# A change to a kernel

A Trainium2 kernel in raw Bass. Each change is traced through the code before it is run; then its result is given, and at the end why.

## The inputs

The reference program's inputs, by name, type and shape:

~~~text
x: float32 [1250, 512]
src: int32 [20000]
dst: int32 [20000]
L0_gnn_adj_norm_sp: float32 [1]
L0_gnn_W: float32 [512, 512]
L0_gnn_b: float32 [512]
L0_gnn_gamma: float32 [512]
L0_gnn_beta: float32 [512]
L0_ffn_router_w: float32 [512, 16]
L0_ffn_router_b: float32 [16]
L0_ffn_w1: float32 [16, 512, 256]
L0_ffn_b1: float32 [16, 256]
L0_ffn_w2: float32 [16, 256, 512]
L0_ffn_b2: float32 [16, 512]
L1_gnn_W_qkv: float32 [1536, 512]
L1_gnn_b_qkv: float32 [1536]
L1_gnn_W_ff: float32 [512, 512]
L1_gnn_b_ff: float32 [512]
L1_ffn_ln_scale: float32 [512]
L1_ffn_ln_bias: float32 [512]
L1_ffn_shared_in_w: float32 [2048, 512]
L1_ffn_shared_out_w: float32 [512, 1024]
L1_ffn_shared_out_b: float32 [512]
L1_ffn_expert_in_w: float32 [2048, 512]
L1_ffn_expert_out_weight: float32 [8, 512, 1024]
L1_ffn_expert_out_bias: float32 [8, 512]
L1_ffn_group_gate_w: float32 [2, 512]
L1_ffn_expert_gate_w: float32 [8, 512]
L1_ffn_group_bias: float32 [2]
L1_ffn_expert_bias: float32 [8]
~~~

## The kernel

This version passes the check below. Parts that the changes do not touch are left out, as marked.

~~~python
import numpy as np
import concourse.bass as bass
from concourse import mybir
from contextlib import ExitStack
F32 = mybir.dt.float32
F32R = mybir.dt.float32r
BF16 = mybir.dt.bfloat16
F16 = mybir.dt.float16
U16 = mybir.dt.uint16
I32 = mybir.dt.int32
ALU = mybir.AluOpType
ACT = mybir.ActivationFunctionType
AX = mybir.AxisListType
N = 1250
D = 512
# ... lines 16 to 20 left out
SPANS = [(0, 500), (500, 500), (1000, 250)]
# ... lines 22 to 25 left out
R1, H1 = 16, 256
TOP1 = 4
HEADS, DK = 8, 64
# ... lines 29 to 35 left out
def shared_memory(nc, *tiles):
    with ExitStack() as here:
        return [here.enter_context(nc.sbuf_tensor(n, s, t)) for n, s, t in tiles]
# ... lines 39 to 44 left out
def adjacency_stage(nc, k, d):
    ctx = ExitStack()
    sb = lambda n, s, t: ctx.enter_context(nc.sbuf_tensor(n, s, t))
    pb = lambda n, s, t: ctx.enter_context(nc.psum_tensor(n, s, t))
    sem = lambda n: nc.alloc_semaphore(name=n)
# ... lines 50 to 65 left out
        before = sb("before", [NT, NT], F32)
# ... lines 67 to 361 left out
class NextNorm:
# ... lines 363 to 377 left out
    def scalar(self, nc, k, act, between=None):
        for t in range(NT + 2):
            if between and t:
                between(t - 1)
            if t < NT:
                act.wait_ge(self.moments, t + 1)
                nc.scalar.activation(k.STD[:, t:t + 1], k.MV[:, t, 1:2], ACT.Sqrt, bias=k.EPSC[0:TP, 0:1]).then_inc(self.std, 1)
            if t >= 2:
                act.wait_ge(self.turned, t - 1)
                nc.scalar.activation(k.XT[:, :, (t - 2) * TP:(t - 1) * TP],
                                     self.banks[(t - 2) % len(self.banks)][:, 0:DC * TP].rearrange("p (c n) -> p c n", n=TP),
                                     ACT.Copy).then_inc(self.taken, 1)
# ... lines 390 to 403 left out
def graph_stage(nc, k, d):
    ctx = ExitStack()
    pb = lambda n, s, t: ctx.enter_context(nc.psum_tensor(n, s, t))
    sem = lambda n: nc.alloc_semaphore(name=n)
    with ctx:
        bank = [pb(f"gbank{i}", [128, 512], F32) for i in range(6)]
# ... lines 410 to 423 left out
        squared, std_done, gain, scaled, back_mm, added = sem("squared"), sem("std_done"), sem("gain"), sem("scaled"), sem("back_mm"), sem("added")
        nextnorm = NextNorm(sem, "m", bank[0:4])
        rows_stored, blank, blanked = sem("rows_stored"), sem("blank"), sem("blanked")
        BLANK = ctx.enter_context(nc.sbuf_tensor("BLANK", [128, D], F32))
        with nc.Block() as block:
            @block.sync
            def _(sp):
# ... lines 431 to 433 left out
                for part in (k.f_rows_in[:, 0:D], k.f_rows_in[:, D:H2], k.f_rows_out):
                    sp.dma_start(part.rearrange("(h p) c -> p h c", p=128),
                                 BLANK[:, :].unsqueeze(1).to_broadcast([128, part.shape[0] // 128, D])).then_inc(blanked, 16)
                for t in range(NT):
                    sp.wait_ge(nextnorm.rows, t + 1)
# ... lines 439 to 442 left out
            def _(dve):
                for t in range(NT + 1):
# ... lines 445 to 450 left out
                    if t:
                        dve.wait_ge(logged, t)
                        dve.wait_ge(unlinked, t)
                        nc.vector.tensor_tensor(k.NM[:, t - 1, :], k.NM[:, t - 1, :], LOGC[(t - 1) % 2][:, :],
                                                ALU.subtract).then_inc(mask_done, 1)
# ... lines 456 to 459 left out
                nc.vector.tensor_scalar(TOTAL[:, :], TOTAL[:, :], 1.0 / N, None, ALU.mult).then_inc(total_step, 1)
# ... lines 461 to 463 left out
                nc.vector.tensor_tensor(SHIFT[:, :], k.COLS[:, 0, :], SHIFT[:, :], ALU.subtract).then_inc(total_step, 1)
# ... lines 465 to 481 left out
            def _(act):
# ... lines 483 to 494 left out
                for n in range(3 * DC):
                    f, (c0, w) = n // 3, SPANS[n % 3]
                    act.wait_ge(z_mm, n + 1)
                    nc.scalar.activation(k.ZT[:, f, c0:c0 + w], bank[n % 6][:, 0:w], ACT.Identity, bias=SHIFT[:, f:f + 1]).then_inc(z_taken, 1)
# ... lines 499 to 504 left out
                nc.scalar.activation(VAR[:, :], VAR[:, :], ACT.Sqrt, bias=k.EPSC[:, 0:1], scale=1.0 / N).then_inc(std_done, 1)
                act.wait_ge(gain, 2)
                act.wait_ge(z_taken, 3 * DC)
                def scale(i, f):
                    c0, w = SPANS[i]
                    nc.scalar.activation(k.ZT[:, f, c0:c0 + w], k.ZT[:, f, c0:c0 + w], ACT.Identity, bias=k.COLS[:, 2, f:f + 1],
                                         scale=GAIN[:, f:f + 1]).then_inc(scaled, 1)
# ... lines 512 to 522 left out
            def _(pe):
# ... lines 524 to 551 left out
                def turn_back(t):
                    for i in range(t * TP // 500, (t * TP + TP - 1) // 500 + 1):
                        pe.wait_ge(scaled, DC * (i + 1))
# ... lines 555 to 559 left out
                def route(t):
                    pe.wait_ge(nextnorm.taken, t + 1)
# ... lines 562 to 582 left out
class Sorted:
    def __init__(self, nc, k, ctx, name, experts, top):
        sb = lambda n, s, t: ctx.enter_context(nc.sbuf_tensor(name + n, s, t))
        sem = lambda n: nc.alloc_semaphore(name=name + n)
# ... lines 587 to 631 left out
    def vector(self, nc, dve, places, totals):
# ... lines 633 to 643 left out
        chain(nc.vector.tensor_scalar(self.TAB[:, 0, :], self.TAB[:, 0, :], WHOLE, None, ALU.subtract))
# ... lines 645 to 649 left out
        for i, shift in enumerate((1, 2, 4, 8)):
# ... lines 651 to 676 left out
    def halves(self, engine, e):
        return engine.value_load(self.TABI[0:1, 0, bass.ds(e, 1)], min_val=1, max_val=(N + HALF_ROWS - 1) // HALF_ROWS)
    def base(self, engine, e):
        return engine.value_load(self.TABI[0:1, 1, bass.ds(e, 1)], min_val=0, max_val=halves_max(self.R, self.K) - 1)
    def total(self, engine):
        least = (N * self.K + HALF_ROWS - 1) // HALF_ROWS
        return engine.value_load(self.TABI[0:1, 2, self.R - 1:self.R], min_val=least, max_val=halves_max(self.R, self.K))
def mixture_stage(nc, k, d):
    ctx = ExitStack()
    sb = lambda n, s, t: ctx.enter_context(nc.sbuf_tensor(n, s, t))
    pb = lambda n, s, t: ctx.enter_context(nc.psum_tensor(n, s, t))
    sem = lambda n: nc.alloc_semaphore(name=n)
    HC = H1 // 128
    BACK = 6
# ... lines 691 to 696 stand in the diff
    rows_out = k.rows_out
    with ctx:
        W1 = [sb(f"W1_{p}", [128, DC, H1], F32) for p in range(2)]
        W2 = [sb(f"W2_{p}", [128, HC, D], F32) for p in range(2)]
        B1 = sb("B1", [128, HC, R1], F32)
        BIAS = sb("BIAS", [128, HC, HM], F32)
# ... lines 703 to 727 left out
        GT = sb("GT", [R1, N], F32)
        COL = sb("COL", [TP, 3, NT], F32)
        D1 = Sorted(nc, k, ctx, "m_", R1, TOP1)
        bank = [k.score[:, 512 * i:512 * (i + 1)] for i in range(3)] + [k.turn[:, 512 * i:512 * (i + 1)] for i in range(3)] + [k.message[:, :], k.ff[:, :]]
        ybank, tbank, hbank = bank[0:4], bank[4:6], bank[6:8]
        nextnorm = NextNorm(sem, "a", bank[3:5])
        w_ready = [sem(f"w_ready{p}") for p in range(2)]
# ... lines 735 to 746 left out
        def last_turn(engine, ahead=0):
            least, most = ((n - RING) // RING * RING - ahead for n in ((N * TOP1 + HALF_ROWS - 1) // HALF_ROWS, halves_max(R1, TOP1)))
            return engine.value_load(TURN_I[0:1, bass.ds(ahead // 2, 1)], min_val=least, max_val=most)
        with nc.Block() as block:
            @block.sync
            def _(sp):
                def load_weights(e, p):
                    sp.dma_start(W1[p][:, :, :], w1v[bass.ds(e, 1)].rearrange("o p c h -> p (o c) h")).then_inc(w_ready[p], 16)
                    sp.dma_start(W2[p][:, :, :], w2v[bass.ds(e, 1)].rearrange("o p c f -> p (o c) f")).then_inc(w_ready[p], 16)
# ... lines 756 to 766 left out
                sp.sem_inc(out_stored, 32)
# ... lines 768 to 779 left out
            def _(pool):
# ... lines 781 to 784 left out
                pool.wait_ge(k.bias_in, 48)
                pool.tensor_scalar(k.BQK[0:DK, :], k.BQK[0:DK, :], -SCALE, None, ALU.mult).then_inc(k.scaled, 1)
                pool.wait_ge(k.wqk_in[0], 16)
                pool.tensor_scalar(k.WQK[0][:, :, 0:DK], k.WQK[0][:, :, 0:DK], -SCALE, None, ALU.mult).then_inc(k.scaled, 1)
# ... lines 789 to 794 left out
                for i in range(RING):
                    pool.indirect_dma_start(SLOTS[:, i, :], None, k.rows[:, :],
                                            bass.IndirectOffsetOnAxis(WHO[:, i:i + 1], 0)).then_inc(row_in[i], 16)
                    if i:
                        pool.wait_ge(row_in[i - 1], 16)
                        pool.sem_inc(gathered, 1)
# ... lines 801 to 806 left out
                with pool.Fori(RING, turn, RING) as n:
                    for i in range(RING):
                        pool.wait_ge(current, n + i + 1)
                        pool.sem_inc(passed, 1)
                        pool.tensor_copy(NOW[:, i:i + 1], WHO[:, bass.ds(n + i, 1)]).then_inc(chosen, 1)
                        pool.wait_ge(chosen, n + i - RING + 2)
                        pool.sem_inc(passed, 1)
# ... lines 814 to 816 left out
                        pool.sem_inc(gathered, 1)
                pool.wait_ge(row_in[RING - 1], 4 * turn)
                pool.sem_inc(gathered, 1)
                pool.wait_ge(tail_in, 16 * LAST)
                pool.sem_inc(gathered, LAST + 2)
                pool.wait_ge(bias_added, NT)
                for r in range(TOP1):
                    pool.wait_ge(out_stored, 16 * stored[r] + 32)
                    pool.sem_inc(passed, 1)
                    for t in range(NT):
                        n = NT * r + t
                        if n >= BACK:
# ... lines 829 to 834 stand in the diff
                dve.wait_ge(numbered, 3)
                nc.vector.tensor_copy(COUNT[:, :], COUNT_I[:, :]).then_inc(numbered, 1)
                nc.vector.tensor_copy(TOKEN[:, :], TOKEN_I[:, :]).then_inc(numbered, 1)
                for e in range(R1):
# ... lines 839 to 850 left out
                nc.vector.tensor_tensor(LG[:, :, :], LG[:, :, :], COL[:, 0, :].unsqueeze(2).to_broadcast([TP, NT, R1]),
                                        ALU.subtract).then_inc(shifted, 1)
# ... lines 853 to 868 left out
                nc.vector.tensor_scalar(PLACE[:, 0, :], PLACE[:, 0, :], WHOLE, None, ALU.subtract).then_inc(settled, 1)
# ... lines 870 to 884 left out
                nc.vector.tensor_scalar(TURN[:, :], TURN[:, :], WHOLE, float(RING), ALU.subtract, ALU.mult).then_inc(settled, 1)
# ... lines 886 to 895 left out
                nc.vector.tensor_tensor(OWNER, BEGUN[:, :, 0:R1], BEGUN[:, :, 1:R1 + 1], ALU.subtract).then_inc(settled, 1)
# ... lines 897 to 911 left out
                for r in range(TOP1):
                    for t in range(NT):
# ... lines 914 to 916 left out
                            dve.wait_ge(back_added, n - NT + 1)
                        nc.vector.scalar_tensor_tensor(out=k.X[:, t, :], in0=RES[:, n % BACK, :], scalar=D1.WEIGHT[:, r, t:t + 1],
                                                       in1=k.X[:, t, :], op0=ALU.mult, op1=ALU.add).then_inc(back_added, 1)
                        if r == TOP1 - 1:
# ... lines 921 to 926 stand in the diff
                nc.scalar.activation(D1.GATE[:, :, :], LG[:, :, :], ACT.Exp).then_inc(exped, 1)
                for g, (t0, n) in enumerate(GROUPS):
                    act.wait_ge(gates_turned, g + 1)
                    nc.scalar.activation(GT[:, t0 * TP:(t0 + n) * TP], (hbank + ybank[3:4])[g][0:R1, 0:n * TP], ACT.Copy).then_inc(gates_copied, 1)
# ... lines 931 to 951 left out
                def half(g, rows, which):
                    for h in range(HC):
                        act.wait_ge(hid_mm, HC * g + h + 1)
                        nc.scalar.activation(HID[:, h, :], hbank[h][:, 0:HALF_ROWS], ACT.Relu,
                                             bias=BIAS[:, h, bass.ds(g, 1)]).then_inc(hid_done, 1)
# ... lines 957 to 961 left out
                act.sem_inc(y_copied, 1)
                act.sem_inc(current, RING)
                copy_current(0, SLOTS, slice(0, 1))
                copy_turned(0)
                copy_current(1, SLOTS, slice(1, 2))
                act.wait_ge(settled, OWNED_AT + 3 + 2 * HC)
                with act.Fori(0, ahead) as g:
# ... lines 969 to 975 stand in the diff
                pe.wait_ge(vstep, 11)
                for g, (t0, n) in enumerate(GROUPS):
                    for t in range(n):
                        last = nc.tensor.transpose((hbank + ybank[3:4])[g][0:R1, t * TP:(t + 1) * TP], D1.GATE[:, t0 + t, :], k.IDENT[0:TP, 0:TP])
                    last.then_inc(gates_turned, 1)
                pe.wait_ge(gates_copied, 3)
                def add_bias(t):
                    if 3 <= t < 7:
                        pe.wait_ge(bias_kept, t - 2)
                    bank = (hbank + ybank[0:1])[t % 3] if t < 7 else ybank[t - 6]
                    nc.tensor.matmul(bank[0:TP, :], GT[:, t * TP:(t + 1) * TP], k.B2[:, :], start=True, stop=True).then_inc(bias_mm, 1)
# ... lines 987 to 1004 left out
                with pe.Fori(0, R1 // 2) as u:
                    for p in range(2):
                        halves, base = D1.halves(pe, 2 * u + p), D1.base(pe, 2 * u + p)
                        with pe.Fori(base, base + halves) as g:
                            pe.wait_ge(w_ready[p], 32 * u + 32)
# ... lines 1010 to 1021 left out
                def project_first(t):
                    pe.wait_ge(nextnorm.taken, t + 1)
                    if t == 0:
                        pe.wait_ge(k.wv_in, 16)
                        pe.wait_ge(k.scaled, 2)
                    i = t // 4
                    for c in range(DC):
                        last = nc.tensor.matmul(bank[i][0:TP, 128 * (t % 4):128 * (t % 4 + 1)], k.XT[:, c, t * TP:(t + 1) * TP], k.WV[:, c, :],
                                                start=c == 0, stop=c == DC - 1)
                    if t in (3, 7, 9):
                        last.then_inc(k.v_mm, 1)
                        c0, w = SPANS[i]
                        for c in range(DC):
                            last = nc.tensor.matmul(bank[5 + i][:, 0:w], k.WQK[0][:, c, :], k.XT[:, c, c0:c0 + w], start=c == 0, stop=c == DC - 1)
                        last.then_inc(k.proj_mm, 1)
                nextnorm.tensor(nc, k, pe, project_first)
def load_projections(sp, k, d):
    sp.dma_start(k.BQK[:, :], d["qk_b"]).then_inc(k.bias_in, 16)
    sp.dma_start(k.BV[:, :], d["v_b"].rearrange("(a n) -> a n", a=1).to_broadcast([TP, D])).then_inc(k.bias_in, 16)
    sp.dma_start(k.BFF[:, :], d["ff_b"].rearrange("(a n) -> a n", a=1).to_broadcast([TP, D])).then_inc(k.bias_in, 16)
# ... lines 1042 to 1044 left out
def attention_stage(nc, k, d):
    ctx = ExitStack()
    sb = lambda n, s, t: ctx.enter_context(nc.sbuf_tensor(n, s, t))
    pb = lambda n, s, t: ctx.enter_context(nc.psum_tensor(n, s, t))
    sem = lambda n: nc.alloc_semaphore(name="t_" + n)
    UNITS = HEADS * NT
    UP, DOWN = slice(0, DK), slice(DK, 2 * DK)
# ... lines 1052 to 1055 left out
    LAST = HEADS * PLACE - 1 + OUT
    PREPARED = [LAST - 8, LAST - 7, LAST - 5, LAST - 3]
    def unit(s, stage):
        g, t = divmod(s - stage, PLACE)
# ... lines 1060 to 1068 stand in the diff
        PTL = [sb(f"PTL{p}", [TP, NT, 2 * TP], F32R) for p in range(2)]
        MTH = [sb(f"MTH{p}", [128, 2 * TP], F32R) for p in range(2)]
        MTL = [sb(f"MTL{p}", [128, 2 * TP], F32R) for p in range(2)]
        WFF = sb("WFF", [128, D], F32)
# ... lines 1073 to 1076 left out
        DEN = sb("DEN", [TP, UNITS], F32)
        score, turn, message, ff = k.score, k.turn, k.message, k.ff
        zeroed_scaled = sem("zeroed_scaled")
        bff_added = sem("bff_added")
# ... lines 1081 to 1087 stand in the diff
        den_step = sem("den_step")
        ff_mm, ff_scaled = sem("ff_mm"), sem("ff_scaled")
        out_added = [sem(f"out_added{p}") for p in range(2)]
        pt = lambda part, u, t0, n: part[u // 2 % 2][:, t0:t0 + n, TP * (u % 2):TP * (u % 2 + 1)]
        turn_tile = lambda t: turn[0:TP, 512 * (t // 4) + TP * (t % 4):512 * (t // 4) + TP * (t % 4 + 1)]
        def projected(g, i, half, w):
            bank = (turn[:, 1024:1536], message, ff)[i] if g == 0 else score[:, 512 * i:512 * (i + 1)]
            return bank[half, 0:w]
# ... lines 1096 to 1099 left out
        def pt_tiles(part, u, t0, n):
            nb = (n + 3) // 4
            return pt(part, u, t0, n).rearrange("p (b t) n -> p b t n", b=nb)
        with nc.Block() as block:
            @block.sync
            def _(sp):
                def load_ff(g):
                    for half in (UP, DOWN):
                        sp.dma_start(WFF[half, :], d["ff_w"][DK * g:DK * (g + 1), :]).then_inc(wff_in, 16)
                load_ff(0)
                for g in range(HEADS):
# ... lines 1111 to 1114 left out
                    if g + 2 < HEADS:
                        sp.wait_ge(proj_mm, 3 * g + 3)
# ... lines 1117 to 1120 left out
                sp.wait_ge(proj_mm, 3 * HEADS)
                for j, row in enumerate((d["ln_scale"], d["ln_bias"])):
# ... lines 1123 to 1126 left out
                for h in range(2):
                    if h:
                        sp.wait_ge(masked, UNITS - NT + 3)
                    for q in range(2):
                        c0 = H2 * q + 512 * h
# ... lines 1132 to 1138 stand in the diff
                        pool.wait_ge(out_added[u % 2], 16 * ((u - NT) // 2 + 1))
                    pool.dma_start(k.X[:, u % NT, :], OUTS[u % 2][:, :], accum_op=ALU.add).then_inc(out_added[u % 2], 16)
                for g in range(HEADS):
                    if g:
                        pool.wait_ge(k.wqk_in[g % 2], 16 * (g // 2 + 1))
                        pool.wait_ge(zeroed_scaled, g)
                        if g == 1:
                            pool.wait_ge(bff_added, NT)
                        pool.tensor_scalar(k.WQK[g % 2][:, :, UP], k.WQK[g % 2][:, :, UP], -SCALE, None, ALU.mult).then_inc(zeroed_scaled, 1)
                    if g == 0:
                        pool.wait_ge(zeroed_scaled, 1)
# ... lines 1150 to 1157 left out
            def _(dve):
                dve.wait_ge(k.bias_in, 48)
                dve.wait_ge(k.scaled, 2)
                def v_bias(j):
                    for i, (t0, n) in enumerate(GROUPS):
# ... lines 1163 to 1167 left out
                def qk_rest(g, spans):
                    for i in spans:
                        c0, w = SPANS[i]
                        dve.wait_ge(qk_high, 9 * g + 3 * i + 3)
                        nc.vector.scalar_tensor_tensor(out=Q[DOWN, c0:c0 + w], in0=projected(g, i, UP, w), scalar=BQK[UP, g:g + 1],
                                                       in1=Q[UP, c0:c0 + w], op0=ALU.add, op1=ALU.subtract).then_inc(qk_low, 1)
                        nc.vector.scalar_tensor_tensor(out=KLOW[UP, c0:c0 + w], in0=projected(g, i, DOWN, w), scalar=BQK[DOWN, g:g + 1],
                                                       in1=KHIGH[DOWN, c0:c0 + w], op0=ALU.add, op1=ALU.subtract).then_inc(qk_low, 1)
# ... lines 1176 to 1187 left out
                def message_rest(p):
# ... lines 1189 to 1191 left out
                    nc.vector.tensor_tensor(MTL[p % 2][:, :], message[:, 0:2 * TP], MTH[p % 2][:, :], ALU.subtract).then_inc(msg_low, 1)
                def prob_rest(u):
                    if u >= 4:
                        dve.wait_ge(msg_mm, u // 2 - 1)
                    for i, (t0, n) in enumerate(HALVES):
                        dve.wait_ge(prob_high, 2 * u + i + 1)
                        nc.vector.tensor_tensor(pt_tiles(PTL, u, t0, n), turn_tiles(t0, n), pt_tiles(k.PTH, u, t0, n),
                                                ALU.subtract).then_inc(prob_low, 1)
                def ff_rest(g):
# ... lines 1201 to 1203 left out
                    nc.vector.tensor_tensor(WFFL[g % 2][:, :], WFF[:, :], WFFH[g % 2][:, :], ALU.subtract).then_inc(wff_low, 1)
                def v_rest(j):
# ... lines 1206 to 1208 left out
                    for h in range(2):
                        last = nc.vector.tensor_tensor(VS[:, :, h, DOWN], V[:, :, DK * h:DK * (h + 1)], VS[:, :, h, UP], ALU.subtract)
# ... lines 1211 to 1222 left out
                def expert_low(i):
                    dve.wait_ge(k.wex_high, i + 1)
                    nc.vector.tensor_tensor(k.WEXLOW[:, i // 2, i % 2, :, :], k.WEX[:, i // 2, i % 2, :, :], k.WEXHIGH[:, i // 2, i % 2, :, :],
                                            ALU.subtract).then_inc(k.wex_low, 1)
                for s in range(LAST + 1):
# ... lines 1228 to 1240 left out
                        message_rest(u // 2)
                    if s in PREPARED:
                        expert_low(PREPARED.index(s))
# ... lines 1244 to 1250 stand in the diff
                        if t == 4 and g % 2 == 0:
                            v_rest(g // 2)
            @block.scalar
            def _(act):
                act.wait_ge(k.bias_in, 48)
                act.wait_ge(k.scaled, 2)
                def qk_first(g, spans):
                    for i in spans:
                        c0, w = SPANS[i]
                        act.wait_ge(proj_mm, 3 * g + i + 1)
                        nc.scalar.activation(Q[UP, c0:c0 + w], projected(g, i, UP, w), ACT.Identity, bias=BQK[UP, g:g + 1]).then_inc(qk_high, 1)
                        for half in (DOWN, UP):
                            nc.scalar.activation(KHIGH[half, c0:c0 + w], projected(g, i, DOWN, w), ACT.Identity,
                                                 bias=BQK[DOWN, g:g + 1]).then_inc(qk_high, 1)
                def exponent(u):
                    act.wait_ge(masked, u + 1)
                    nc.scalar.activation(PROB[u % 3][:, :], PROB[u % 3][:, :], ACT.Exp, bias=TOP[:, u:u + 1], scale=-1.0,
# ... lines 1268 to 1279 left out
                def prob_first(u):
                    if u >= 4:
                        act.wait_ge(msg_mm, u // 2 - 1)
                    for i, (t0, n) in enumerate(HALVES):
# ... lines 1284 to 1290 left out
                def v_first(j):
# ... lines 1292 to 1294 left out
                    for h in range(2):
                        nc.scalar.activation(VS[:, :, h, UP], V[:, :, DK * h:DK * (h + 1)], ACT.Copy).then_inc(v_high, 1)
# ... lines 1297 to 1300 left out
                for s in range(LAST + 1):
# ... lines 1302 to 1306 left out
                        scale_out(u)
                    u = unit(s, MESSAGE)
                    if u is not None and u % 2 == 0:
                        message_first(u // 2)
# ... lines 1311 to 1317 stand in the diff
                        if t == 4 and g % 2 == 0:
                            v_first(g // 2)
                    if s in PREPARED:
                        expert_high(PREPARED.index(s))
                act.wait_ge(k.moments, NT // 2)
                nc.scalar.activation(k.STD[:, 0:NT // 2], k.MV[:, 0:NT // 2, 1], ACT.Sqrt, bias=k.EPSQ[0:TP, 0:1], scale=1.0 + EPS).then_inc(k.std, 1)
            @block.tensor
            def _(pe):
# ... lines 1326 to 1335 left out
                def project_qk(g, spans):
                    pe.wait_ge(zeroed_scaled, g + 1)
                    pe.wait_ge(masked, NT * g)
                    for i in spans:
                        c0, w = SPANS[i]
                        if g % 2 == 0:
                            pe.wait_ge(v_biased, 3 * (g // 2) + i + 1)
                        for c in range(DC):
                            last = nc.tensor.matmul(score[:, 512 * i:512 * i + w], k.WQK[g % 2][:, c, :], k.XT[:, c, c0:c0 + w],
                                                    start=c == 0, stop=c == DC - 1)
                        last.then_inc(proj_mm, 1)
                def scores(u):
                    g, t = divmod(u, NT)
                    if t == 0:
                        pe.wait_ge(qk_high, 9 * g + 9)
                        pe.wait_ge(qk_low, 6 * g + 6)
                        if g == 0:
                            pe.wait_ge(zeroed_scaled, 1)
# ... lines 1354 to 1356 left out
                    for c0, w in SPANS:
                        col = c0 * 256 // 250
                        for part, K in enumerate((KHIGH, KLOW)):
                            last = nc.tensor.matmul(blocks5(score[0:TP, col:col + w * 256 // 250]), Q[:, t * TP:(t + 1) * TP],
                                                    five(K[:, c0:c0 + w]), start=part == 0, stop=part == 1)
                    last.then_inc(score_mm, 1)
                def out(u):
# ... lines 1364 to 1368 left out
                    mine = slice(TP * (u % 2), TP * (u % 2 + 1))
# ... lines 1370 to 1410 left out
def feedforward_stage(nc, k, d):
    ctx = ExitStack()
    sb = lambda n, s, t: ctx.enter_context(nc.sbuf_tensor(n, s, t))
    pb = lambda n, s, t: ctx.enter_context(nc.psum_tensor(n, s, t))
    sem = lambda n: nc.alloc_semaphore(name=n)
    HC = H2 // 128
# ... lines 1417 to 1425 left out
    with ctx:
# ... lines 1427 to 1459 left out
        bank = [pb(f"fbank{i}", [128, 512], F32) for i in range(6)]
# ... lines 1461 to 1465 left out
        bias_in, lower_done = sem("f_bias_in"), sem("f_lower")
# ... lines 1467 to 1475 left out
        shared_high, shared_low, first_high, first_low, late_high, late_low = sem("shared_high"), sem("shared_low"), sem("first_high"), sem("first_low"), sem("late_high"), sem("late_low")
# ... lines 1477 to 1483 left out
        half = lambda h: slice(HC // 2 * h, HC // 2 * (h + 1))
# ... lines 1485 to 1490 left out
        with nc.Block() as block:
            @block.sync
            def _(sp):
# ... lines 1494 to 1496 left out
                sp.dma_start(EB[0:R2, :], d["expert_out_b"]).then_inc(bias_in, 16)
                sp.dma_start(EB[R2:R2 + 1, :], d["shared_out_b"].rearrange("(a n) -> a n", a=1)).then_inc(bias_in, 16)
# ... lines 1499 to 1515 left out
                sp.sem_inc(out_stored, 32)
# ... lines 1517 to 1535 left out
            def _(pool):
# ... lines 1537 to 1541 left out
                for h in range(2):
                    pool.dma_start(WRAW[:, half(h), :], woutv[1][:, half(h), :]).then_inc(raw_in[h], 16)
# ... lines 1544 to 1551 left out
                for h in range(2):
                    pool.wait_ge(w_low, h + 1)
                    pool.dma_start(WRAW[:, half(h), :], woutv[2][:, half(h), :]).then_inc(raw_in[h], 16)
                for e in range(1, R2):
                    if e == 1:
                        pool.wait_ge(ex_mm, 2 * ER)
                    else:
                        pool.wait_ge(y_mm, ends[e - 2])
                        pool.sem_inc(passed, 1)
                    for h in range(2):
                        pool.wait_ge(raw_in[h], 16 * (e + 1))
                        pool.tensor_copy(WHIGH[e % 2][:, half(h), :], WRAW[:, half(h), :]).then_inc(w_high, 1)
                        pool.wait_ge(w_high, 2 * e + h + 1)
                        pool.tensor_tensor(WLOW[e % 2][:, half(h), :], WRAW[:, half(h), :], WHIGH[e % 2][:, half(h), :],
                                           ALU.subtract).then_inc(w_low, 1)
                        pool.wait_ge(w_low, 2 * e + h + 1)
                        if e + 1 < R2:
                            pool.dma_start(WRAW[:, half(h), :], woutv[e + 2][:, half(h), :]).then_inc(raw_in[h], 16)
                pool.memset(CT, 1.0).then_inc(ones_done, 1)
                pool.wait_ge(out_stored, 16 * ends[R2 - 1] + 32)
                pool.sem_inc(passed, 1)
                for q in range(2):
                    pool.wait_ge(slots_in[q], 16 * ends[R2 - 1] + 32)
                    pool.sem_inc(passed, 1)
                    pool.wait_ge(slots_low[q], ends[R2 - 1] + 1)
                    pool.sem_inc(passed, 1)
# ... lines 1578 to 1584 left out
            def _(dve):
# ... lines 1586 to 1593 left out
                def low_rows(t):
                    dve.wait_ge(x_high, t + 1)
                    dve.wait_ge(logit_mm, t + 1)
                    nc.vector.tensor_tensor(XLOW[:, :, t * TP:(t + 1) * TP], XT[:, :, t * TP:(t + 1) * TP],
                                            XHIGH[:, :, t * TP:(t + 1) * TP], ALU.subtract).then_inc(x_low, 1)
                def centre(t):
                    if t >= ROWS:
                        dve.wait_ge(turned, t - ROWS + 1)
                    nc.vector.scalar_tensor_tensor(out=XN[:, t % ROWS, :], in0=k.X[:, t, :], scalar=k.MV[:, t, 0:1], in1=k.LNROWS[:, 0, :],
                                                   op0=ALU.subtract, op1=ALU.mult).then_inc(centred, 1)
# ... lines 1604 to 1608 left out
                def invert(part):
                    dve.wait_ge(k.std, part + 1)
# ... lines 1611 to 1730 left out
                def split_first(j):
                    dve.wait_ge(first_high, j + 1)
                    nc.vector.tensor_tensor(HIDLOW[:, j, :], HIDFIRST[:, j, :], HIDHIGH[:, j, :], ALU.subtract).then_inc(first_low, 1)
                def split_weights(part):
                    dve.wait_ge(shared_high, part + 1)
                    nc.vector.tensor_tensor(SHAREDLOW[:, :, :], WSHARED[:, :, :], SHAREDHIGH[:, :, :], ALU.subtract).then_inc(shared_low, 1)
                def late_rows(j):
                    for i, (c0, w) in enumerate(SPANS):
# ... lines 1739 to 1741 left out
                        nc.vector.tensor_tensor(SILU[m % 2][:, 0:w], SILU[m % 2][:, 0:w], bank[2 * place(m) + 1][:, 0:w], ALU.mult).then_inc(hid_done, 1)
                        dve.wait_ge(late_high, m - 5)
                        nc.vector.tensor_tensor(HIDLOW[:, j % HP, c0:c0 + w], SILU[m % 2][:, 0:w], HIDHIGH[:, j % HP, c0:c0 + w],
                                                ALU.subtract).then_inc(late_low, 1)
                def add_shared(part):
                    for t in range(NT):
                        dve.wait_ge(shared_mm, NT * part + t + 1)
                        nc.vector.tensor_tensor(k.X[:, t, :], k.X[:, t, :], bank[2 + t % 4][0:TP, :], ALU.add).then_inc(shared_added, 1)
# ... lines 1750 to 1767 left out
            def _(act):
# ... lines 1769 to 1774 left out
                nc.scalar.activation(k.STD[:, rest], k.MV[:, rest, 1], ACT.Sqrt, bias=k.EPSQ[0:TP, 0:1], scale=1.0 + EPS).then_inc(k.std, 1)
# ... lines 1776 to 1780 left out
                for m in range(ER):
# ... lines 1782 to 1787 left out
                    nc.scalar.activation(SILU[m % 2][0:TP, :], bank[2 * (m % 3)][0:TP, :], ACT.Silu).then_inc(ex_silu, 1)
# ... lines 1789 to 1794 left out
                def weights_high(e):
                    for h in range(2):
                        act.wait_ge(raw_in[h], 16 * (e + 1))
                        nc.scalar.activation(WHIGH[e % 2][:, half(h), :], WRAW[:, half(h), :], ACT.Copy).then_inc(w_high, 1)
                def shared_rows(j):
                    for i, (c0, w) in enumerate(SPANS):
# ... lines 1801 to 1807 left out
                        nc.scalar.activation(SILU[m % 2][:, 0:w], bank[2 * b][:, 0:w], ACT.Silu).then_inc(silu_done, 1)
# ... lines 1809 to 1812 left out
                def slots_high_part(g, q):
                    act.wait_ge(slots_turned[q], g + 1)
                    nc.scalar.activation(SHIGH[:, half(q), :], bank[q][:, :].rearrange("p (c n) -> p c n", n=128), ACT.Copy).then_inc(slots_high[q], 1)
# ... lines 1816 to 1821 left out
                act.sem_inc(y_copied, 2)
                with act.Fori(0, total) as g:
# ... lines 1824 to 1826 left out
                    act.sem_inc(passed, 1)
                    act.wait_ge(y_mm, g + 1)
                    nc.scalar.activation(OUT[:, bass.ds(g % 2, 1), :], Y[:, bass.ds(g % 2, 1), :], ACT.Copy).then_inc(y_copied, 1)
                def late_rows(j):
                    for i, (c0, w) in enumerate(SPANS):
# ... lines 1832 to 1837 left out
                        nc.scalar.activation(SILU[m % 2][:, 0:w], bank[2 * place(m)][:, 0:w], ACT.Silu).then_inc(silu_done, 1)
                        act.wait_ge(hid_done, m + 1)
                        nc.scalar.activation(HIDHIGH[:, j % HP, c0:c0 + w], SILU[m % 2][:, 0:w], ACT.Copy).then_inc(late_high, 1)
                def split_weights(part):
                    act.wait_ge(shared_in, 16 * (part + 1))
# ... lines 1843 to 1847 left out
                for j in range(2):
                    nc.scalar.activation(HIDHIGH[:, j, :], HIDFIRST[:, j, :], ACT.Copy).then_inc(first_high, 1)
                for j in range(2, HC):
# ... lines 1851 to 1855 left out
                    if j == HP - 1:
                        act.wait_ge(ones_done, 1)
                        for g, (t0, n) in enumerate(GROUPS):
                            act.wait_ge(cnt_turned, g + 1)
                            nc.scalar.activation(CT[0:R2, t0 * TP:(t0 + n) * TP], (bank[0:2] + [Y[:, 0, :]])[g][0:R2, 0:n * TP], ACT.Copy).then_inc(cnt_copied, 1)
            @block.tensor
            def _(pe):
# ... lines 1863 to 1956 left out
                def shared_out(part):
                    pe.wait_ge(shared_low, part + 1)
                    for t in range(NT):
                        pe.wait_ge(late_low, 3 * HP * (part + 1) - 6 - 2 + t * TP // 500 if t * TP < 1000 else 3 * HP * (part + 1) - 6)
                        if t < 4:
                            pe.wait_ge(hid_done, 3 * HP * (part + 1) - 1 + t // 2)
                        if NT * part + t >= 4:
                            pe.wait_ge(shared_added, NT * part + t - 3)
# ... lines 1965 to 1975 left out
                pe.wait_ge(bias_in, 32)
# ... lines 1977 to 1988 left out
def program(nc, d):
    with ExitStack() as ctx:
        sb = lambda n, s, t: ctx.enter_context(nc.sbuf_tensor(n, s, t))
# ... lines 1992 to 1998 left out
        k.rows = nc.dram_tensor("m_rows", (N, D), F32, kind="Internal").ap()
# ... lines 2000 to 2005 left out
        k.wqk_in = [ctx.enter_context(nc.semaphore(f"wqk_in{p}")) for p in range(2)]
        k.wv_in = ctx.enter_context(nc.semaphore("wv_in"))
        k.wex_in = [ctx.enter_context(nc.semaphore(f"wex_in{h}")) for h in range(H2 // 512)]
        k.wex_high, k.wex_low, k.scale_in, k.gate_in = (ctx.enter_context(nc.semaphore(n)) for n in ("wex_high", "wex_low", "f_scale_in", "f_gate_in"))
        k.bias_in, k.scaled, k.v_mm, k.proj_mm = (ctx.enter_context(nc.semaphore(n)) for n in ("t_bias_in", "t_scaled", "t_v_mm", "t_proj_mm"))
        k.stats, k.moments, k.std = (ctx.enter_context(nc.semaphore(n)) for n in ("f_stats", "f_moments", "f_std"))
        k.WEX, k.WEXHIGH = shared_memory(nc, gap("before_wex", NT * D), ("WEX", [128, H2 // 512, 2, DC, 512], F32), ("WEXHIGH", [128, H2 // 512, 2, DC, 512], F32R))[1:]
        k.WEXLOW = shared_memory(nc, gap("before_low", NT * D), ("WEXLOW", [128, H2 // 512, 2, DC, 512], F32R))[1]
        with ExitStack() as graph:
            with ExitStack() as rows:
                k.XN = rows.enter_context(nc.sbuf_tensor("XN", [TP, NT, D], F32))
            k.PTH = [graph.enter_context(nc.sbuf_tensor(f"PTH{p}", [TP, NT, 2 * TP], F32R)) for p in range(2)]
            graph.enter_context(nc.sbuf_tensor("rows_end", [TP, NT * D - 4 * NT * TP], F32))
            k.XT = graph.enter_context(nc.sbuf_tensor("XT", [128, DC, N], F32))
            k.NM = graph.enter_context(nc.sbuf_tensor("NM", [TP, NT, N], F32))
            k.RW = graph.enter_context(nc.sbuf_tensor("RW", [128, DC, R1], F32))
            k.RB = graph.enter_context(nc.sbuf_tensor("RB", [TP, R1], F32))
            k.LG = graph.enter_context(nc.sbuf_tensor("LG", [TP, NT, R1], F32))
            k.B2 = graph.enter_context(nc.sbuf_tensor("B2", [R1, D], F32))
            with ExitStack() as gnn:
                k.ZT, = shared_memory(nc, ("ZT", [128, DC, N], F32))
                k.AT = gnn.enter_context(nc.sbuf_tensor("AT", [TP, NT, N], F32))
# ... lines 2028 to 2035 left out
            k.LNROWS, k.GW, k.GB = shared_memory(nc, ("LNROWS", [TP, 2, D], F32), ("GW", [128, DC, G2 + R2], F32), ("GB", [TP, G2 + R2], F32))
            k.WQK = [graph.enter_context(nc.sbuf_tensor(f"WQK{p}", [128, DC, 128], F32)) for p in range(2)]
            k.WV = graph.enter_context(nc.sbuf_tensor("WV", [128, DC, 128], F32))
            k.BQK = graph.enter_context(nc.sbuf_tensor("BQK", [128, HEADS], F32))
            k.BV = graph.enter_context(nc.sbuf_tensor("BV", [TP, D], F32))
# ... lines 2041 to 2046 stand in the diff
            for first, last in runs(used):
                nc.gpsimd.sem_clear(range(first, last + 1))
            attention_stage(nc, k, d)
            nc.extend_free_semaphores(used)
        feedforward_stage(nc, k, d)
def layout(nc, inputs):
# ... lines 2053 to 2060 left out
    wqkv = inputs["L1_gnn_W_qkv"].reshape(3, HEADS, DK, D)
    bqkv = inputs["L1_gnn_b_qkv"].reshape(3, HEADS, DK)
    arrays |= {
        "qk_w": wqkv[0:2].transpose(1, 3, 0, 2).reshape(HEADS, D, 2 * DK), "v_w": wqkv[2].reshape(D, D).T,
        "qk_b": bqkv[0:2].transpose(0, 2, 1).reshape(2 * DK, HEADS), "v_b": bqkv[2].reshape(D),
# ... lines 2066 to 2080 left out
    d["out"] = nc.dram_tensor("out", (N, D), F32, kind="ExternalOutput").ap()
# ... lines 2082 to 2091 left out
~~~

## The check

Each version is built for the chip and then run in the instruction-level simulator with its race detector on. The run must end, and the outputs must be finite and agree with the reference within bounds. A version can fail by a data race, a semaphore race, a deadlock, NaN or inf, wrong values, a read of memory that it has not written, or a refusal by the build. The simulator fills memory that was never written with NaN and refuses most reads of bytes that still belong to an earlier tile.

## Change 1, to the kernel above

~~~diff
--- before.py
+++ after.py
@@ -691,6 +691,7 @@
     HM = halves_max(R1, TOP1) + 5
     RING = 4
     LAST = 7
+    UP, DOWN = slice(0, DK), slice(DK, 2 * DK)
     PLACED_AT = 2 * R1 - 1
     TURN_AT = PLACED_AT + 4
     OWNED_AT = TURN_AT + 5
@@ -829,6 +830,9 @@
                             pool.wait_ge(back_added, n - BACK + 1)
                         pool.indirect_dma_start(RES[:, n % BACK, :], None, rows_out[0:halves_max(R1, TOP1) * HALF_ROWS, :],
                                                 bass.IndirectOffsetOnAxis(D1.INDEX[:, r, t:t + 1], 0)).then_inc(back_in[n % BACK], 16)
+                for p in range(2):
+                    pool.wait_ge(w_ready[p], 16 * R1)
+                pool.memset(k.KLOW[DOWN, :].bitcast(F32), 0.0).then_inc(k.klow_zeroed, 1)
             @block.vector
             def _(dve):
                 dve.sem_inc(vstep, 5)
@@ -921,6 +925,14 @@
                             dve.wait_ge(back_added, n + 1)
                             nextnorm.vector(nc, k, dve, t)
                 nextnorm.vector(nc, k, dve, NT)
+                dve.wait_ge(k.bias_in, 48)
+                dve.wait_ge(k.scaled, 2)
+                for i, (c0, w) in enumerate(SPANS):
+                    dve.wait_ge(k.qk_high, 3 * i + 3)
+                    nc.vector.scalar_tensor_tensor(out=k.Q[DOWN, c0:c0 + w], in0=bank[5 + i][UP, 0:w], scalar=k.BQK[UP, 0:1],
+                                                   in1=k.Q[UP, c0:c0 + w], op0=ALU.add, op1=ALU.subtract).then_inc(k.qk_low, 1)
+                    nc.vector.scalar_tensor_tensor(out=k.KLOW[UP, c0:c0 + w], in0=bank[5 + i][DOWN, 0:w], scalar=k.BQK[DOWN, 0:1],
+                                                   in1=k.KHIGH[DOWN, c0:c0 + w], op0=ALU.add, op1=ALU.subtract).then_inc(k.qk_low, 1)
             @block.scalar
             def _(act):
                 act.wait_ge(shifted, 1)
@@ -969,7 +981,27 @@
                     half(g, SLOTS, bass.ds((g + 2) % RING, 1))
                 with act.Fori(ahead, total) as g:
                     half(g, TAIL, bass.ds((g - ahead) % LAST, 1))
-                nextnorm.scalar(nc, k, act)
+                def first_high(i, part):
+                    c0, w = SPANS[i]
+                    if part == 0:
+                        act.wait_ge(k.proj_mm, i + 1)
+                        nc.scalar.activation(k.Q[UP, c0:c0 + w], bank[5 + i][UP, 0:w], ACT.Identity, bias=k.BQK[UP, 0:1]).then_inc(k.qk_high, 1)
+                    else:
+                        half = (DOWN, UP)[part - 1]
+                        nc.scalar.activation(k.KHIGH[half, c0:c0 + w], bank[5 + i][DOWN, 0:w], ACT.Identity,
+                                             bias=k.BQK[DOWN, 0:1]).then_inc(k.qk_high, 1)
+                def first_span(t):
+                    if t >= 8:
+                        first_high(0, t - 8)
+                for p in range(2):
+                    act.wait_ge(w_ready[p], 16 * R1)
+                act.wait_ge(k.bias_in, 48)
+                act.wait_ge(k.scaled, 2)
+                nextnorm.scalar(nc, k, act, first_span)
+                first_high(0, 2)
+                for i in (1, 2):
+                    for part in range(3):
+                        first_high(i, part)
             @block.tensor
             def _(pe):
                 D1.tensor(nc, pe, k, tbank[0], tbank[1])
@@ -1060,9 +1092,9 @@
         return NT * g + t - 2 if 0 <= g < HEADS and t >= 2 else None
     with ctx:
         BQK, BV, BFF = k.BQK, k.BV, k.BFF
-        Q = sb("Q", [128, N], F32R)
-        KHIGH = sb("KHIGH", [128, N], F32R)
-        KLOW = sb("KLOW", [128, N], F32R)
+        for name in ("q_room", "khigh_room", "klow_room"):
+            sb(name, [128, N], F32)
+        Q, KHIGH, KLOW = k.Q, k.KHIGH, k.KLOW
         V = sb("V", [TP, NT, 128], F32)
         VS = sb("VS", [TP, NT, 2, 2 * DK], F32R)
         PROB = [sb(f"PROB{p}", [TP, N], F32) for p in range(3)]
@@ -1081,7 +1113,7 @@
         wff_in, wff_high, wff_low = sem("wff_in"), sem("wff_high"), sem("wff_low")
         v_mm, proj_mm = k.v_mm, k.proj_mm
         v_biased, v_high, v_low = sem("v_biased"), sem("v_high"), sem("v_low")
-        qk_high, qk_low = sem("qk_high"), sem("qk_low")
+        qk_high, qk_low = k.qk_high, k.qk_low
         score_mm, masked, exped = sem("score_mm"), sem("masked"), sem("exped")
         turned, prob_high, prob_low = sem("turned"), sem("prob_high"), sem("prob_low")
         msg_mm, msg_high, msg_low = sem("msg_mm"), sem("msg_high"), sem("msg_low")
@@ -1132,7 +1164,8 @@
                         sp.dma_start(k.WEX[:, h, q, :, :], d["in_w"][1, :, c0:c0 + 512].rearrange("(c p) f -> p c f", p=128)).then_inc(k.wex_in[h], 16)
             @block.gpsimd
             def _(pool):
-                pool.memset(KLOW[DOWN, :].bitcast(F32), 0.0).then_inc(zeroed_scaled, 1)
+                pool.wait_ge(k.klow_zeroed, 1)
+                pool.sem_inc(zeroed_scaled, 1)
                 def add_out(u):
                     pool.wait_ge(ff_scaled, u + 1)
                     if u >= NT:
@@ -1244,7 +1277,7 @@
                     if g < HEADS:
                         if t == 0 and g % 2 == 0:
                             v_bias(g // 2)
-                        if t < 2:
+                        if g and t < 2:
                             qk_rest(g, SHARES[t])
                         if t == 3:
                             ff_rest(g)
@@ -1311,7 +1344,7 @@
                     if unit(s, MASK) is not None:
                         exponent(unit(s, MASK))
                     if g < HEADS:
-                        if t < 2:
+                        if g and t < 2:
                             qk_first(g, SHARES[t])
                         if t == 3:
                             ff_first(g)
@@ -2041,6 +2074,8 @@
             k.BFF = graph.enter_context(nc.sbuf_tensor("BFF", [TP, D], F32))
             k.score, k.turn, k.message, k.ff = (graph.enter_context(nc.psum_tensor(n, [128, w], F32))
                                                 for n, w in (("score", 1536), ("turn", 1536), ("message", 512), ("ff", 512)))
+            k.Q, k.KHIGH, k.KLOW = shared_memory(nc, ("Q", [128, N], F32R), ("KHIGH", [128, N], F32R), ("KLOW", [128, N], F32R))
+            k.qk_high, k.qk_low, k.klow_zeroed = (graph.enter_context(nc.semaphore(n)) for n in ("t_qk_high", "t_qk_low", "t_klow_zeroed"))
             before = nc.snapshot_sems()
             mixture_stage(nc, k, d)
             used = sorted(nc.allocated_since(before))
~~~

### Trace

1. The hunks, in order:
 - Mixture constants: adds `UP, DOWN`.
 - Mixture gpsimd: waits `w_ready[p] >= 16 * R1`, memsets `k.KLOW[DOWN, :]`, increments `k.klow_zeroed`.
 - Mixture vector: six `scalar_tensor_tensor` over `bank[5 + i]`, writing `k.Q[DOWN]` and `k.KLOW[UP]`, incrementing `k.qk_low`.
 - Mixture scalar: `first_high`, `first_span` as `between` of `nextnorm.scalar`, then a tail; writes `k.Q[UP]` and both halves of `k.KHIGH`, increments `k.qk_high`.
 - Attention allocation: three rooms instead of Q, KHIGH, KLOW.
 - Attention semaphores: `qk_high, qk_low` become the shared ones.
 - Attention gpsimd: memset replaced by a wait and a `sem_inc`.
 - Attention vector and scalar: `if g and t < 2`, so head 0 is skipped.
 - Program: `shared_memory` for Q, KHIGH, KLOW and three semaphores, before the snapshot.

2. Addresses. `shared_memory` closes its stack on return, so the next allocations take the same bytes. In the mixture these are W1 (2 x 4*256*4 = 8192 bytes) and W2 (2 x 2*512*4 = 8192), 16384 in all. Q, KHIGH and KLOW take 3 * 1250 * 4 = 15000, inside W1 and W2. In attention the first three `sb` calls are the rooms, of the same size, so V and the rest stay clear. Growth is nil.

3. Can the early writes hit weights still in use? Each `w_ready[p]` gets 32 per expert over 8 experts, which is 256 = 16 * 16, so every load has landed. Scalar writes Q only after `k.proj_mm >= 1`, which comes from a matmul issued after all expert matmuls; the Trainium skill's TensorE page says matmuls complete in program order. The pool memset comes after `out_stored, 16 * stored[r] + 32` for the last r, whose stored rows depend on the W2 products. DVE follows `k.qk_high`. These closures hold.

4. Semaphore lifetime. `k.qk_high`, `k.qk_low` and `k.klow_zeroed` are made before `before = nc.snapshot_sems()`, so the clear over `used` does not touch them and their values carry into attention. The carried count therefore has to be exactly 9 for qk_high and 6 for qk_low. DVE gives 3 spans * 2 = 6.

5. Operands. `projected(0, i, ...)` is `(turn[:, 1024:1536], message, ff)[i]`, the same as `bank[5]`, `bank[6]`, `bank[7]`. Scale and bias are settled by `k.scaled >= 2` and `k.bias_in >= 48`. The DVE instructions have one PSUM tensor input each, as the skill requires. KLOW[DOWN] is zeroed by pool before `klow_zeroed`.

6. Count of qk_high in the mixture. `nextnorm.scalar` runs `for t in range(NT + 2)` with `if between and t: between(t - 1)`. N = 1250, the bank packing of four TP columns in 512, and `t in (3, 7, 9)` give TP = 125, NT = 10. So t runs 0..11.
 - t = 1: `first_span(0)`, nothing.
 - t = 5: `first_span(4)`, nothing.
 - t = 9: `first_span(8)` calls `first_high(0, 0)`; count 1.
 - t = 10: `first_span(9)` calls `first_high(0, 1)`; count 2.
 - t = 11: `first_span(10)` calls `first_high(0, 2)`; count 3.
 The explicit `first_high(0, 2)` after the loop repeats the last call; count 4. Then spans 1 and 2 give six more; count 10, not 9.

7. Could this hang first? `first_high(0, 0)` at t = 9 needs `proj_mm >= 1`, from `project_first(3)`, which needs `taken >= 4`. The scalar loop gives taken 4 at t = 5. It proceeds. The surplus only makes later waits pass earlier.

8. Effect inside the mixture. Span 0: DVE passes `k.qk_high >= 3` and reads bank 5, UP then DOWN. The repeated `first_high(0, 2)` on scalar reads `bank[5][DOWN]` with nothing between it and the DVE reads. Span 1: DVE waits for 6; the count is 4 before the span, so parts 0 and 1 reach 6, and part 2 (scalar reading `bank[6][DOWN]`) is unordered with DVE reading `bank[6][DOWN]`. The PSUM page counts read against read by two engines on one bank and quadrant as a collision. Span 2 is alike at 9. The values DVE needs, `Q[UP]` and `KHIGH[DOWN]`, are from parts 0 and 1 and are complete, so no number is wrong here.

9. Effect in attention. The block end orders the head 0 data. For g = 1 the count starts at 10. Scalar parts for the spans are numbered 11..19. PE in `scores(10)` waits `pe.wait_ge(qk_high, 9 * g + 9)`, that is 18, and `qk_low >= 12`. Value 18 is the eighth part: span 2, `KHIGH[DOWN]`. DVE for span 2 also waits 9 + 6 + 3 = 18, so its qk_low increments do not cover the ninth part. The ninth part is `nc.scalar.activation(KHIGH[half, c0:c0 + w], projected(g, i, DOWN, w), ...)` with half = UP, reading score bank 2 and writing `KHIGH[UP, 1000:1250]`.

10. Is that write ordered with PE by something else? `scores` multiplies by `five(K[:, c0:c0 + w])`, all 128 partitions of KHIGH, so it reads those bytes. It also writes `score[0:TP, ...]`, the bank the ninth part reads. `masked` and `exped` for unit 10 come after these scores. The lines left out at 1354-1356 sit in `scores` and are not visible, but the printed waits meant for this hand-over, qk_high and qk_low, no longer include it. The same off-by-one recurs for every g up to 7.

11. Semaphore race? All qk_high increments come from scalar activations in one queue, and the clear does not include it; the fault is a wait that is one too low against the data, not an ambiguous one. The pool change is sound: `klow_zeroed` reaches 1 once and `zeroed_scaled` gets 1 as before.

12. Weighing. The repeated `first_high(0, 2)` is certain in the count on every schedule. Met first is the unordered sharing of bank 5 and bank 6 between scalar and vector in the mixture; if read against read is not reported, there is still, later, the unordered KHIGH[UP] write against the score matmul of head 1, with the score bank written under a scalar read. Both are accesses to one memory that nothing orders. Wrong values would need the late write to really lose, which is less likely to be seen first. The forecast is a data race.

Verdict before the run: it fails with a data race (chance of passing: 5 in 100).

### Result

The version failed with a data race.

~~~text
PsumBankConflict: PSUM bank conflict (core 0): Activation READ(turn) and the earlier DVE READ(turn) both use PSUM bank 5, partitions 64-95, and nothing orders them: the earlier instruction is DVE instruction #699 and engine Activation is only synchronized with DVE instructions through #697.
Prior Instruction I-3699 : DVE TensorScalarPtr out=[dt.float32r@KLOW_set:[[1250, 64], [1, 500]]] in=[dt.float32@turn_set+99328:[[1536, 64], [1, 500]], dt.float32@BQK_set+512:[[8, 64], [1, 1]], dt.float32r@KHIGH_set+80000:[[1250, 64], [1, 500]]] op0=AluOpType.add reverse0=False op1=AluOpType.subtract reverse1=False apply_transpose=False is_tensor_scalar_addr=False is_scalar_tensor_tensor=True is_tensor_tensor_scan=False negate_second_output=False  update:S[t_qk_low]++1
Current Instruction I-3949 : ACT Activation out=[dt.float32r@KHIGH_set:[[1250, 64], [1, 500]]] in=[dt.float32@turn_set+99328:[[1536, 64], [1, 500]], dt.float32@BQK_set+512:[[8, 64], [1, 1]], 1, 0] func=ActivationFunctionType.Identity  update:S[t_qk_high]++1
~~~

## Trying a fix

Steps 6 and 8 found it. ACT I-3949, writing `KHIGH[UP, 0:500]`, is the repeated `first_high(0, 2)`; DVE I-3699 (#699) is span 0's `KLOW[UP]` instruction. Both read bank 5, partitions 64-95. Each part must run once, before DVE's wait; deleting the repeat restores nine increments.

~~~diff
--- before.py
+++ after.py
@@ -999,5 +999,4 @@
                 act.wait_ge(k.scaled, 2)
                 nextnorm.scalar(nc, k, act, first_span)
-                first_high(0, 2)
                 for i in (1, 2):
                     for part in range(3):
~~~

Calls of `between` with 8, 9 and 10 give span 0 its three parts, and the tail gives six more. The DVE waits for 3, 6 and 9 then cover every ACT read of their bank, and the carried 9 makes `9 * g + 9` exact in attention. Remaining risks are faults this one hid: the early Q, KHIGH and KLOW writes over W1 and W2, and the three semaphores released with `graph` at nonzero counts before `feedforward_stage`. Chance of passing: 85 in 100.

The patched version passed the check.

By the count of the calls each mixture part now runs once, and the pass shows that nothing else which the check detects stood behind the fault; the patched version was not run on a chip. The patch cures the fault. It gives up no overlap and no part of the change, since the removed call only wrote the same values again. The forecast's risks, the early writes over W1 and W2 and the released semaphores, raised no report.

## Why change 1 failed

The deciding rule, from the Trainium skill's PSUM page, is that accesses by two engines to one bank and quadrant must be ordered, reads against reads included. Before the change, `qk_first` issued each part once, and DVE's wait for `9 * g + 3 * i + 3` covered all three reads of a span.

A chip can be harmed: that page measured `PSUM_COLLISION` and wrong data for overlapping ScalarE and VectorE reads. Whether these two overlap in time on a chip is not run.

The trace in hindsight. The trace's forecast was right. Step 6 decided it by counting the calls, and step 8 named the reported pair. The message settles step 12's doubt: read against read is reported, and is met first. Step 8 goes too far with "so no number is wrong here": the inputs are complete, but on a chip reads that collide can themselves return wrong data, and DVE's read of the bank is one of the two.

The second fault, in steps 9 and 10, follows from the same count: a wait for 18 leaves out the part with `KHIGH[UP, 1000:1250]`. It was not run separately, and that nothing else orders that write is only likely, as lines 1354-1356 are unseen. The patched version does not have it, since its count enters attention at 9. Step 3's closure of the W2 reads leans on `stored`, whose definition is left out.

To carry over. When work moves into a per-step hook, run the hook over its whole range, last trip included, before accepting a call placed after the loop. Then compare the semaphore's total with every later wait, above all where the semaphore carries into the next stage.
